# A change to a kernel

A Trainium2 kernel in raw Bass. Each change is traced through the code before it is run; then its result is given, and at the end why.

## The inputs

From the reference program:

~~~python
kernel_name = 'mk_vit_tower_cls_d1_tok_img768_r4_4b7ce9'
~~~

The reference program's inputs, by name, type and shape:

~~~text
x: float32 [64, 3, 224, 224]
cls_tok: float32 [1, 1, 192]
L0_tok_W_lin: float32 [192, 768]
L0_tok_b_lin: float32 [192]
L0_tok_cls_token: float32 [1, 192]
L0_attn_w_qkv: float32 [576, 192]
L0_attn_w_proj: float32 [192, 192]
L0_attn_b_proj: float32 [192]
L0_ffn_w_in: float32 [1024, 192]
L0_ffn_g_in: float32 [192]
L0_ffn_w_out: float32 [192, 512]
L0_ffn_g_out: float32 [512]
~~~

## The kernel

This version passes the check below. Parts that the changes do not touch are left out, as marked.

~~~python
from contextlib import ExitStack
import numpy as np
import concourse.bass as bass
from concourse import mybir
ALU = mybir.AluOpType
ACT = mybir.ActivationFunctionType
F32 = mybir.dt.float32
F32R = mybir.dt.float32r
BF16 = mybir.dt.bfloat16
AX = mybir.AxisListType
IMGS = 64
GRID = 14
PATCHES = GRID * GRID
TOKENS = PATCHES + 2
TT = TOKENS // 2
TILE = 128
TILES = IMGS * TOKENS // TILE
KDIM = 768
KC = KDIM // 128
D = 192
DC = D // 2
HEADS = 12
DH = D // HEADS
GROUPS = 3
PAIRS = HEADS // 2
QK = 2 * D
FF = 512
FC = FF // 128
LN_EPS = 1e-5
NORM_EPS = 1e-6
EPS_Q = 1e-5
MAGIC = 12582912.0
BANK = 512
XSLOT = 3
XPLACES = XSLOT * TOKENS
BBUF = 3
TBUF = 4
HRING = 16
XRING = 5 * TOKENS
QRING = 4 * TOKENS
ORING = 8 * TILE
def first_image(i):
    return TILE * i // TOKENS
def final_image(i):
    return (TILE * i + TILE - 1) // TOKENS
def final_tile(b):
    return (TOKENS * b + TOKENS - 1) // TILE
def half_steps():
    top, turn, soft, out = [], [], [], []
    for b in range(IMGS):
        for g in range(GROUPS):
            top.append(max(top[-1] + 1 if top else 0, 2 * (final_tile(b) + 2) + 2))
        turn.append(top[-1])
        for g in range(GROUPS):
            soft.append(max(soft[-1] + 1 if soft else 0, turn[-1] + 1))
        out.append(soft[-1] + 2)
    return top, turn, soft, out
MAX_AT, NMAX_AT, EXP_AT, OUT_AT = half_steps()
VALUE_AT = [EXP_AT[GROUPS * b] - 1 for b in range(IMGS)]
def projection_steps():
    steps = []
    for i in range(TILES):
        steps.append(max(steps[-1] + 1 if steps else 0, (OUT_AT[final_image(i)] + 1) // 2))
    return steps
PROJ_AT = projection_steps()
STEPS = PROJ_AT[-1] + 7
def tile_at(s):
    return [s] if 0 <= s < TILES else []
def at(when, s):
    return [when.index(s)] if s in when else []
def token_runs(i):
    runs, p = [], 0
    while p < TILE:
        half, at = divmod((TILE * i + p) % TOKENS, TT)
        n = min(TILE - p, TT - at)
        runs.append((p, half, at, n))
        p += n
    return runs
def beyond(i):
    return max(0, TILE * i % XPLACES + TILE - XPLACES)
def pieces(at, size, ring):
    at %= ring
    n = min(size, ring - at)
    return [(at, 0, n)] + ([(0, n, size - n)] if n < size else [])
def copies(stretches, size, ring):
    return np.cumsum([len(pieces(size * n, size, ring)) for n in range(stretches)]).tolist()
X_COPIES = copies(TILES, TILE, XRING)
Q_COPIES = copies(TILES, TILE, QRING)
O_COPIES = copies(IMGS, TOKENS, ORING)
MARGINS = np.cumsum([beyond(i) > 2 for i in range(TILES)]).tolist()
def runs_loaded(i, ring):
    return sum(len(token_runs(n)) for n in range(i % ring, i + 1, ring))
def build(nc, ins, out):
    (x_d, wlin_d, bias_d, wqkv_d, wproj_d, bproj_d, win_d, wout_d, gin_d, gout_d,
     cos_d, sin_d, ident_d, onehot_d) = ins
    out_rows = out.rearrange("a n d -> (a n) d")
    with ExitStack() as ctx:
        def sb(name, shape, dt=F32):
            return ctx.enter_context(nc.sbuf_tensor(name, shape, dt))
        def pb(name, shape, dt=F32):
            return ctx.enter_context(nc.psum_tensor(name, shape, dt))
        def sem(name):
            return ctx.enter_context(nc.semaphore(name))
        wlin = sb("wlin", [128, KC, D])
        wqkv = sb("wqkv", [DC, 2, 3 * D])
        wproj = sb("wproj", [DC + 1, 2, D])
        win = sb("win", [DC, 2, 2 * FF])
        wout = sb("wout", [128, FC, D])
        winq = sb("winq", [DC, 2, 2 * FF], BF16)
        woutq = sb("woutq", [128, FC, D], BF16)
        gin = sb("gin", [128, D])
        gout = sb("gout", [128, FF])
        ident = sb("ident", [128, 128])
        onehotf = sb("onehotf", [128, GROUPS, TT])
        onehot = sb("onehot", [128, GROUPS, TT], F32R)
        ones = sb("ones", [128, 128])
        mhalf = sb("mhalf", [128, 1])
        wabs = sb("wabs", [128, 2])
        wmean = sb("wmean", [128, 2])
        wscale = sb("wscale", [128, 2])
        wstep = sb("wstep", [128, 2])
# ... lines 122 to 127 left out
        qk = sb("qk", [128, 2, QK])
        ropec = sb("ropec", [128, QK])
        ropes = sb("ropes", [128, QK])
        qkp = sb("qkp", [128, 2, 2 * HEADS, 2 * DH])
        qkT = sb("qkT", [128, 2 * GROUPS, QRING])
        qkTr = sb("qkTr", [128, 2 * GROUPS, QRING], F32R)
        nmax = sb("nmax", [TT, 2, 2, 128])
        nmaxT = sb("nmaxT", [128, TOKENS], F32R)
        vaug = sb("vaug", [TT, 2, 2, HEADS, 32])
        prob = sb("prob", [TT, 2, HEADS, TOKENS])
        osb = sb("osb", [128, 2, GROUPS, TOKENS])
        rden = sb("rden", [TT, 2, HEADS])
        on = sb("on", [TT, 2, D])
        onT = sb("onT", [DC + 1, 2, ORING])
        st1 = sb("st1", [128, TBUF, 6])
        mv1 = sb("mv1", [128, TBUF, 2])
# ... lines 144 to 176 left out
        score = pb("score", [128, 4, BANK])
        turn = pb("turn", [128, 4, BANK])
        loaded_embed = sem("loaded_embed")
        loaded_attn = sem("loaded_attn")
        loaded_ffn = sem("loaded_ffn")
        setup_pool = sem("setup_pool")
        setup_dve = sem("setup_dve")
# ... lines 184 to 203 left out
        qkT_copied = sem("qkT_copied")
        qkT_rounded = sem("qkT_rounded")
        maxin_ready = sem("maxin_ready")
        max_done = sem("max_done")
        nmaxT_ready = sem("nmaxT_ready")
        nmaxT_copied = sem("nmaxT_copied")
        st_ready = sem("st_ready")
        exp_done = sem("exp_done")
        v_ready = sem("v_ready")
        v_copied = sem("v_copied")
        pv_ready = sem("pv_ready")
        o_copied = sem("o_copied")
        oT_ready = sem("oT_ready")
# ... lines 217 to 238 left out
        qy = sem("qy")
        yr_ready = sem("yr_ready")
        yiT_ready = sem("yiT_ready")
        yiT_copied = sem("yiT_copied")
        ffout_ready = sem("ffout_ready")
        out_ready = sem("out_ready")
        SETUP_POOL = 6
        ATTN_LOADS = 16 * 8
        FFN_LOADS = 16 * 6
        SUM_STEP = 5
        bank_of = {}
        block = ctx.enter_context(nc.Block())
        @block.sync
        def _(sp):
            def load(b):
                if b >= XSLOT:
                    sp.wait_ge(embedded, final_tile(b - XSLOT) + 1)
                at = TOKENS * (b % XSLOT)
                sp.dma_start(xp[:, :, at + TOKENS - PATCHES:at + TOKENS], x_d[b, :, :, :])\
                    .then_inc(x_loaded[b % XSLOT], 16)
            def load_margin(i):
                if MARGINS[i] > 1:
                    sp.wait_ge(embedded, MARGINS.index(MARGINS[i] - 1) + 1)
                n = beyond(i) - (TOKENS - PATCHES)
                at = XPLACES + TOKENS - PATCHES
                sp.dma_start(xp[:, :, at:at + n], x_d[final_image(i), :, :, 0:n]).then_inc(margin_loaded, 16)
            def load_bias(i):
                if i >= BBUF:
                    sp.wait_ge(h_ready, i - BBUF + 1)
                for p, half, at, n in token_runs(i):
                    sp.dma_start(bias[p:p + n, i % BBUF, :], bias_d[at:at + n, half, :])\
                        .then_inc(bias_loaded[i % BBUF], 16)
            def load_rope(i):
                if i >= TBUF:
                    sp.wait_ge(rope_done, i - TBUF + 1)
                for p, half, at, n in token_runs(i):
                    for k, table in ((0, cos_d), (1, sin_d)):
                        sp.dma_start(rope[p:p + n, i % TBUF, k, :], table[at:at + n, half, D:D + DH])\
                            .then_inc(rope_loaded[i % TBUF], 16)
            def store(i):
                sp.wait_ge(out_ready, i + 1)
                if i >= TBUF:
                    sp.wait_ge(stored[i % TBUF], 16 * (i // TBUF))
                sp.dma_start(out_rows[TILE * i:TILE * (i + 1), :], h[:, i % HRING, :]).then_inc(stored[i % TBUF], 16)
            load(0)
            sp.dma_start(wlin[...], wlin_d).then_inc(loaded_embed, 16)
            load_bias(0)
            load(1)
            load_bias(1)
            for t, d in ((ident, ident_d), (wqkv, wqkv_d), (wproj[0:DC, :, :], wproj_d),
                         (wproj[DC:DC + 1, 1, :], bproj_d[0:1, :])):
                sp.dma_start(t[...], d).then_inc(loaded_attn, 16)
            for r in range(4):
                sp.dma_start(onehotf[32 * r:32 * r + GROUPS, :, :], onehot_d[0:GROUPS, 0:GROUPS, :])\
                    .then_inc(loaded_attn, 16)
            load_rope(0)
            load_rope(1)
            load(2)
            for t, d in ((win, win_d), (wout, wout_d)):
                sp.dma_start(t[...], d).then_inc(loaded_ffn, 16)
            for t, d in ((gin, gin_d), (gout, gout_d)):
                sp.dma_start(t[0:TT, :], d).then_inc(loaded_ffn, 16)
                sp.dma_start(t[TT:128, :], d[0:128 - TT, :]).then_inc(loaded_ffn, 16)
            for s in range(STEPS):
                for i in tile_at(s + 1):
                    if beyond(i) > TOKENS - PATCHES:
                        load_margin(i)
                    if i > 1:
                        load_bias(i)
                for b in range(IMGS - XSLOT):
                    if final_tile(b) == s - 1:
                        load(b + XSLOT)
                for i in tile_at(s):
                    if i > 1:
                        load_rope(i)
                for i in at(PROJ_AT, s - 6):
                    store(i)
            for p in range(TBUF):
                sp.wait_ge(stored[p], 16 * len(range(p, TILES, TBUF)))
        @block.tensor
        def _(pe):
            last_turn = [0] * 4
            freed_by = [None] * 4
            def take(use, size, freed, count):
                k = min(range(5 - size), key=lambda n: (max(last_turn[n:n + size]), sum(last_turn[n:n + size])))
                for n in range(k, k + size):
                    if freed_by[n] is not None:
                        pe.wait_ge(*freed_by[n])
                    freed_by[n] = (freed, count)
                    last_turn[n] = len(bank_of) + 1
                bank_of[use] = k
                return k
            def take_score(freed, count):
                if score_freed[0] is not None:
                    pe.wait_ge(*score_freed[0])
                score_freed[0] = (freed, count)
            score_freed = [None]
            def weight_sums():
                pe.wait_ge(setup_dve, 7)
                k = take("win", 1, weights_ready, 1)
                pe.matmul(turn[:, k, 0:1], ones[0:DC, :], wabs[0:DC, 0:1], start=True, stop=True).then_inc(wsum_ready, 1)
                k = take("wout", 1, weights_ready, 2)
                pe.matmul(turn[:, k, 0:1], ones[:, :], wabs[:, 1:2], start=True, stop=True).then_inc(wsum_ready, 1)
            def embed(i):
                if i == 0:
                    pe.wait_ge(loaded_embed, 16)
                    pe.wait_ge(x_zeroed, XSLOT + 1)
                for b in range(first_image(i), final_image(i) + 1):
# ... lines 347 to 351 left out
                for c in range(KC):
                    last = pe.matmul(turn[:, k, 0:D], xp[:, c, place:place + TILE], wlin[:, c, :],
                                     start=(c == 0), stop=(c == KC - 1))
                last.then_inc(embedded, 1)
            def transpose_xn(i):
                if i == 0:
                    pe.wait_ge(loaded_attn, ATTN_LOADS)
                pe.wait_ge(xn_ready, i + 1)
                k = take(("xnT", i), 1, xT_copied, X_COPIES[i])
                for c in range(2):
                    last = pe.transpose(turn[0:DC, k, c * TILE:(c + 1) * TILE], xn[:, i % 2, c * DC:(c + 1) * DC],
                                        ident[:, :])
                last.then_inc(xnT_ready, 1)
            def project_qk(i):
                pe.wait_ge(xT_copied, X_COPIES[i])
                k = take(("qk", i), 1, qk_copied, i + 1)
                place = TILE * i % XRING
                for c in range(2):
                    last = pe.matmul(turn[:, k, 0:QK], xT[:, c, place:place + TILE], wqkv[:, c, 0:QK],
                                     start=(c == 0), stop=(c == 1))
                last.then_inc(qk_ready, 1)
            def transpose_qk(i):
                pe.wait_ge(rope_done, i + 1)
                k = take(("qkT", i), 2, qkT_copied, Q_COPIES[i])
                for side in range(2):
                    for g in range(GROUPS):
                        head = side * HEADS + 4 * g
                        last = pe.transpose(turn[:, k + side, g * TILE:(g + 1) * TILE],
                                            qkp[:, i % 2, head:head + 4, :].rearrange("p h d -> p (h d)"),
                                            ident[:, :])
                last.then_inc(qkT_ready, 1)
            def max_scores(n):
                b, g = divmod(n, GROUPS)
                pe.wait_ge(qkT_rounded, Q_COPIES[final_tile(b)])
                take_score(max_done, n + 1)
                place = TOKENS * b % QRING
                for t in range(2):
                    for r in range(4):
                        rows = slice(32 * r, 32 * r + DH)
                        last = pe.matmul(score[0:TT, r, t * TOKENS:(t + 1) * TOKENS],
                                         qkTr[rows, g, place + t * TT:place + (t + 1) * TT],
                                         qkTr[rows, GROUPS + g, place:place + TOKENS], start=True, stop=True)
                last.then_inc(maxin_ready, 1)
            def transpose_max(b):
                pe.wait_ge(max_done, 3 * b + 3)
                k = take(("nmaxT", b), 1, nmaxT_copied, b + 1)
                for t in range(2):
                    last = pe.transpose(turn[:, k, t * TT:(t + 1) * TT], nmax[:, b % 2, t, :], ident[0:TT, 0:TT])
                last.then_inc(nmaxT_ready, 1)
            def exp_scores(n):
                b, g = divmod(n, GROUPS)
                if n == 0:
                    pe.wait_ge(setup_dve, 5)
                pe.wait_ge(nmaxT_copied, b + 1)
                pe.wait_ge(qkT_copied, Q_COPIES[final_tile(b)])
                take_score(exp_done, n + 1)
                place = TOKENS * b % QRING
                for t in range(2):
                    for r in range(4):
                        pe.matmul(score[0:TT, r, t * TOKENS:(t + 1) * TOKENS], onehot[32 * r:32 * r + GROUPS, g, :],
                                  nmaxT[32 * r:32 * r + GROUPS, :], start=True, stop=False)
                    for r in range(4):
                        rows = slice(32 * r, 32 * r + DH)
                        last = pe.matmul(score[0:TT, r, t * TOKENS:(t + 1) * TOKENS],
                                         qkT[rows, GROUPS + g, place + t * TT:place + (t + 1) * TT],
                                         qkT[rows, g, place:place + TOKENS], start=False, stop=True)
                last.then_inc(st_ready, 1)
            def project_v(b):
                pe.wait_ge(xT_copied, X_COPIES[final_tile(b)])
                k = take(("v", b), 1, v_copied, b + 1)
                place = TOKENS * b % XRING
                for t in range(2):
                    for c in range(2):
                        last = pe.matmul(turn[0:TT, k, t * D:(t + 1) * D], xT[:, c, place + t * TT:place + (t + 1) * TT],
                                         wqkv[:, c, QK:3 * D], start=(c == 0), stop=(c == 1))
                last.then_inc(v_ready, 1)
            def weigh_values(n):
                b, g = divmod(n, GROUPS)
                pe.wait_ge(exp_done, n + 1)
                pe.wait_ge(v_copied, b + 1)
                k = take(("pv", n), 1, o_copied, n + 1)
                for t in range(2):
                    for r in range(4):
                        hd = 4 * g + r
                        last = pe.matmul(turn[32 * r:32 * r + 32, k, 0:TOKENS], vaug[:, b % 2, t, hd, :],
                                         prob[:, t, hd, :], start=(t == 0), stop=(t == 1), skip_group_check=True)
                last.then_inc(pv_ready, 1)
            def transpose_o(b):
                pe.wait_ge(o_copied, 3 * b + 3)
                k = take(("oT", b), 2, on_ready, b + 1)
                for t in range(2):
                    for g in range(GROUPS):
                        last = pe.transpose(turn[0:TT, k + t, g * 128:(g + 1) * 128], osb[:, b % 2, g, t * TT:(t + 1) * TT],
                                            ident[:, :])
                last.then_inc(oT_ready, 1)
            def transpose_on(b):
                pe.wait_ge(on_ready, b + 1)
                k = take(("onT", b), 1, onT_copied, O_COPIES[b])
                for c in range(2):
                    for t in range(2):
                        lo = c * TOKENS + t * TT
                        last = pe.transpose(turn[0:DC, k, lo:lo + TT], on[:, t, c * DC:(c + 1) * DC], ident[0:TT, 0:TT])
                last.then_inc(onT_ready, 1)
            def project_out(i):
                pe.wait_ge(onT_copied, O_COPIES[final_image(i)])
                k = take(("proj", i), 1, h2_ready, i + 1)
                place = TILE * i % ORING
                pe.matmul(turn[:, k, 0:D], onT[0:DC, 0, place:place + TILE], wproj[0:DC, 0, :], start=True, stop=False)
                pe.matmul(turn[:, k, 0:D], onT[:, 1, place:place + TILE], wproj[:, 1, :], start=False, stop=True)\
                    .then_inc(proj_ready, 1)
            def transpose_xr(i):
                pe.wait_ge(xr_ready, i + 1)
                k = take(("xiT", i), 1, xiT_copied, i + 1)
                for c in range(2):
                    last = pe.transpose(turn[0:DC, k, c * TILE:(c + 1) * TILE], xr[:, i % 2, c * DC:(c + 1) * DC],
                                        ident[:, :])
                last.then_inc(xiT_ready, 1)
            def ffn_in(i):
                if i == 0:
                    pe.wait_ge(weights_ready, 3)
                pe.wait_ge(xiT_copied, i + 1)
                k = take(("ffin", i), 2, y_ready, i + 1)
                for half in range(2):
                    for c in range(2):
                        last = pe.matmul(turn[:, k + half, :], xiT[:, i % TBUF, c, :],
                                         winq[:, c, half * FF:(half + 1) * FF], start=(c == 0), stop=(c == 1))
                last.then_inc(ffin_ready, 1)
            def transpose_yr(i):
                pe.wait_ge(yr_ready, i + 1)
                k = take(("yiT", i), 1, yiT_copied, i + 1)
                for c in range(FC):
                    last = pe.transpose(turn[:, k, c * TILE:(c + 1) * TILE], yr[:, i % 2, c * 128:(c + 1) * 128],
                                        ident[:, :])
                last.then_inc(yiT_ready, 1)
            def ffn_out(i):
                if i == 0:
                    pe.wait_ge(weights_ready, 4)
                pe.wait_ge(yiT_copied, i + 1)
                k = take(("ffout", i), 1, out_ready, i + 1)
                for c in range(FC):
                    last = pe.matmul(turn[:, k, 0:D], yiT[:, i % 2, c, :], woutq[:, c, :],
                                     start=(c == 0), stop=(c == FC - 1))
                last.then_inc(ffout_ready, 1)
            pe.wait_ge(setup_pool, SETUP_POOL)
            pe.wait_ge(setup_dve, 1)
            for s in range(STEPS):
                if s == SUM_STEP + 1:
# ... lines 499 to 546 left out
        def _(act):
            def copy_xT(i):
                act.wait_ge(xnT_ready, i + 1)
                over = (TILE * (i + 1) - 1 - XRING) // TOKENS
                if over >= 0:
                    act.wait_ge(v_ready, over + 1)
                src = turn[0:DC, bank_of["xnT", i], 0:2 * TILE].rearrange("p (c n) -> p c n", c=2)
                place = TILE * i % XRING
                act.activation(xT[:, :, place:place + TILE], src, ACT.Copy).then_inc(xT_copied, 1)
                for place, lo, n in pieces(TILE * i, TILE, XRING)[1:]:
                    act.activation(xT[:, :, place:place + n], src[:, :, lo:lo + n], ACT.Copy).then_inc(xT_copied, 1)
            def copy_qk(i):
                act.wait_ge(qk_ready, i + 1)
                if i >= 2:
                    act.wait_ge(rope_parts, 2 * (i - 1))
                act.activation(qk[:, i % 2, :], turn[:, bank_of["qk", i], 0:QK], ACT.Copy).then_inc(qk_copied, 1)
            def copy_qkT(i):
                act.wait_ge(qkT_ready, i + 1)
                over = (TILE * (i + 1) - 1 - QRING) // TOKENS
                if over >= 0:
                    act.wait_ge(st_ready, 3 * over + 3)
                k = bank_of["qkT", i]
                src = turn[:, k:k + 2, 0:GROUPS * TILE].rearrange("p a (g n) -> p a g n", g=GROUPS)
                for place, lo, n in pieces(TILE * i, TILE, QRING):
                    act.activation(qkT[:, :, place:place + n].rearrange("p (a g) n -> p a g n", a=2),
                                   src[:, :, :, lo:lo + n], ACT.Copy).then_inc(qkT_copied, 1)
            def copy_maxT(b):
                act.wait_ge(nmaxT_ready, b + 1)
                act.activation(nmaxT[:, :], turn[:, bank_of["nmaxT", b], 0:TOKENS], ACT.Copy).then_inc(nmaxT_copied, 1)
            def exps(n):
                b, g = divmod(n, GROUPS)
                act.wait_ge(st_ready, n + 1)
                if b >= 1:
                    act.wait_ge(pv_ready, n - GROUPS + 1)
                act.activation(prob[:, :, 4 * g:4 * g + 4, :].rearrange("p t r n -> p r t n"),
                               score[0:TT, :, 0:2 * TOKENS].rearrange("p r (t n) -> p r t n", t=2), ACT.Exp,
                               scale=DH ** -0.5).then_inc(exp_done, 1)
            def copy_v(b):
                act.wait_ge(v_ready, b + 1)
                if b >= 2:
                    act.wait_ge(pv_ready, 3 * (b - 1))
                act.activation(vaug[:, b % 2, :, :, 0:DH],
                               turn[0:TT, bank_of["v", b], 0:2 * D].rearrange("p (t h d) -> p t h d", t=2, d=DH),
                               ACT.Copy).then_inc(v_copied, 1)
            def copy_o(n):
                b, g = divmod(n, GROUPS)
                act.wait_ge(pv_ready, n + 1)
                if b >= 2:
                    act.wait_ge(oT_ready, b - 1)
                act.activation(osb[:, b % 2, g, :], turn[:, bank_of["pv", n], 0:TOKENS], ACT.Copy).then_inc(o_copied, 1)
            def copy_onT(b):
                act.wait_ge(onT_ready, b + 1)
                over = (TOKENS * (b + 1) - 1 - ORING) // TILE
                if over >= 0:
                    act.wait_ge(proj_ready, over + 1)
                src = turn[0:DC, bank_of["onT", b], 0:2 * TOKENS].rearrange("p (c n) -> p c n", c=2)
                for place, lo, n in pieces(TOKENS * b, TOKENS, ORING):
                    act.activation(onT[0:DC, :, place:place + n], src[:, :, lo:lo + n], ACT.Copy)\
                        .then_inc(onT_copied, 1)
            def copy_xiT(i):
                act.wait_ge(xiT_ready, i + 1)
                if i >= TBUF:
                    act.wait_ge(ffin_ready, i - TBUF + 1)
                act.activation(xiT[:, i % TBUF, :, :], turn[0:DC, bank_of["xiT", i], 0:2 * TILE].rearrange("p (c n) -> p c n", c=2),
                               ACT.Copy, bias=-MAGIC).then_inc(xiT_copied, 1)
            def tanh_gate(i):
                act.wait_ge(ffin_ready, i + 1)
                act.wait_ge(qx, 4 * i + 4)
                if i >= 2:
                    act.wait_ge(ag_ready, i - 1)
                act.activation(th[:, i % 2, :], turn[:, bank_of["ffin", i] + 1, :], ACT.Tanh, scale=fxh[:, i % TBUF:i % TBUF + 1])\
                    .then_inc(tanh_ready, 1)
            def sum_squares(i):
                act.wait_ge(y_ready, i + 1)
                if i >= 1:
                    act.wait_ge(ss_ready, i)
                act.activation(junk[:, :], y[:, i % 2, :], ACT.Square, accum_out=ss[:, i % TBUF:i % TBUF + 1])\
                    .then_inc(ss_ready, 1)
            def round_x(i):
                act.wait_ge(qx, 4 * i + 4)
                if i >= 2:
                    act.wait_ge(xiT_ready, i - 1)
                act.activation(xr[:, i % 2, :], u[:, i % TBUF, :], ACT.Copy, scale=sx[:, i % TBUF:i % TBUF + 1],
                               bias=MAGIC).then_inc(xr_ready, 1)
            def round_y(i):
                act.wait_ge(qy, 4 * i + 4)
                if i >= 2:
                    act.wait_ge(yiT_ready, i - 1)
                act.activation(yr[:, i % 2, :], yg[:, i % 2, :], ACT.Copy, scale=sy[:, i % TBUF:i % TBUF + 1],
                               bias=MAGIC).then_inc(yr_ready, 1)
            def copy_yiT(i):
                act.wait_ge(yiT_ready, i + 1)
                if i >= 2:
                    act.wait_ge(ffout_ready, i - 1)
                act.activation(yiT[:, i % 2, :, :], turn[:, bank_of["yiT", i], :].rearrange("p (c n) -> p c n", c=FC), ACT.Copy,
                               bias=-MAGIC).then_inc(yiT_copied, 1)
            act.wait_ge(setup_pool, SETUP_POOL)
            for s in range(STEPS):
                for i in at(PROJ_AT, s - 5):
                    round_y(i)
                for i in tile_at(s - 1):
                    copy_xT(i)
                for b in at(OUT_AT, 2 * s - 1):
# ... lines 650 to 678 left out
                for b in at(OUT_AT, 2 * s):
                    copy_onT(b)
                for i in at(PROJ_AT, s - 2):
                    sum_squares(i)
        @block.vector
        def _(dve):
            def copy_onehot():
                dve.wait_ge(loaded_attn, ATTN_LOADS)
                for r in range(4):
                    rows = slice(32 * r, 32 * r + GROUPS)
                    dve.tensor_copy(onehot[rows, :, :], onehotf[rows, :, :]).then_inc(setup_dve, 1)
            def sum_weights():
                dve.wait_ge(loaded_ffn, FFN_LOADS)
                dve.tensor_reduce(wabs[0:DC, 0:1], win[:, :, :], AX.XY, ALU.add, apply_absolute_value=True)\
                    .then_inc(setup_dve, 1)
                dve.tensor_reduce(wabs[:, 1:2], wout[:, :, :], AX.XY, ALU.add, apply_absolute_value=True)\
                    .then_inc(setup_dve, 1)
            def scale_weights():
                dve.wait_ge(wsum_ready, 2)
                dve.tensor_scalar(wmean[:, 0:1], turn[:, bank_of["win"], 0:1], 1.0 / (2 * FF * D), EPS_Q, ALU.mult,
                                  ALU.max).then_inc(weights_ready, 1)
                dve.tensor_scalar(wmean[:, 1:2], turn[:, bank_of["wout"], 0:1], 1.0 / (FF * D), EPS_Q, ALU.mult,
                                  ALU.max).then_inc(weights_ready, 1)
                dve.wait_ge(weights_ready, 2)
                dve.reciprocal(wscale[:, :], wmean[:, :]).then_inc(setup_dve, 1)
                dve.tensor_scalar(wstep[:, 0:1], wmean[:, 0:1], 0.5, None, ALU.mult).then_inc(setup_dve, 1)
                dve.tensor_scalar(wstep[:, 1:2], wmean[:, 1:2], 1.0, None, ALU.mult).then_inc(setup_dve, 1)
                dve.wait_ge(setup_dve, 10)
                dve.tensor_scalar(win[:, :, :], win[:, :, :], wscale[0:DC, 0:1], MAGIC, ALU.mult, ALU.add)\
                    .then_inc(setup_dve, 1)
            def round_win():
                dve.wait_ge(setup_dve, 11)
                dve.tensor_scalar(win[:, :, :], win[:, :, :], MAGIC + 1.0, MAGIC - 1.0, ALU.min, ALU.max)\
                    .then_inc(setup_dve, 1)
                dve.wait_ge(setup_dve, 12)
                dve.tensor_scalar(winq[:, :, :], win[:, :, :], MAGIC, None, ALU.subtract).then_inc(weights_ready, 1)
            def round_wout():
                dve.tensor_scalar(wout[:, :, :], wout[:, :, :], wscale[:, 1:2], MAGIC, ALU.mult, ALU.add)\
                    .then_inc(setup_dve, 1)
                dve.wait_ge(setup_dve, 13)
                dve.tensor_scalar(wout[:, :, :], wout[:, :, :], MAGIC + 1.0, MAGIC - 1.0, ALU.min, ALU.max)\
                    .then_inc(setup_dve, 1)
                dve.wait_ge(setup_dve, 14)
                dve.tensor_scalar(woutq[:, :, :], wout[:, :, :], MAGIC, None, ALU.subtract).then_inc(weights_ready, 1)
            def add_bias(i):
                dve.wait_ge(embedded, i + 1)
                dve.wait_ge(bias_loaded[i % BBUF], 16 * runs_loaded(i, BBUF))
                if i >= HRING:
                    dve.wait_ge(stored[i % TBUF], 16 * ((i - HRING) // TBUF + 1))
                dve.tensor_tensor(h[:, i % HRING, :], turn[:, bank_of["embed", i], 0:D], bias[:, i % BBUF, :], ALU.add).then_inc(h_ready, 1)
            def stats(i, entered, st, mv, done):
                dve.wait_ge(entered, i + 1)
                dve.bn_stats(st[:, i % TBUF, :], h[:, i % HRING, :]).then_inc(done, 1)
                dve.wait_ge(done, 2 * i + 1)
                dve.bn_aggr(mv[:, i % TBUF, :], st[:, i % TBUF, :]).then_inc(done, 1)
            def row_max(n):
                b, g = divmod(n, GROUPS)
                dve.wait_ge(maxin_ready, n + 1)
                if b >= 2:
                    dve.wait_ge(nmaxT_ready, b - 1)
                dve.tensor_reduce(nmax[:, b % 2, :, :].rearrange("p t (r j) -> p r t j", r=4)[:, :, :, g],
                                  score[0:TT, :, 0:2 * TOKENS].rearrange("p r (t n) -> p r t n", t=2),
                                  AX.X, ALU.max, negate=True).then_inc(max_done, 1)
            def normalise(b):
                dve.wait_ge(oT_ready, b + 1)
                k = bank_of["oT", b]
                o = turn[0:TT, k:k + 2, 0:GROUPS * 128].rearrange("p t (h d) -> p t h d", d=32)
                dve.reciprocal(rden[:, :, :], o[:, :, :, DH]).then_inc(rden_ready, 1)
                dve.wait_ge(rden_ready, b + 1)
                if b >= 1:
                    dve.wait_ge(onT_ready, b)
                dve.tensor_tensor(on[:, :, :].rearrange("p t (h d) -> p t h d", d=DH), o[:, :, :, 0:DH],
                                  rden[:, :, :].unsqueeze(3).broadcast_to([TT, 2, HEADS, DH]),
                                  ALU.mult).then_inc(on_ready, 1)
            def residual(i):
                dve.wait_ge(proj_ready, i + 1)
                dve.tensor_tensor(h[:, i % HRING, :], turn[:, bank_of["proj", i], 0:D], h[:, i % HRING, :], ALU.add).then_inc(h2_ready, 1)
            def gain_x(i):
                dve.wait_ge(stats2, 2 * i + 2)
                if i >= TBUF:
                    dve.wait_ge(xr_ready, i - TBUF + 1)
                dve.scalar_tensor_tensor(out=u[:, i % TBUF, :], in0=h[:, i % HRING, :],
                                         scalar=mv2[:, i % TBUF, 0:1], in1=gin[:, :], op0=ALU.subtract,
                                         op1=ALU.mult).then_inc(u_ready, 1)
                dve.wait_ge(u_ready, i + 1)
                dve.tensor_reduce(amax[:, i % TBUF:i % TBUF + 1], u[:, i % TBUF, :], AX.X, ALU.max,
                                  apply_absolute_value=True).then_inc(amax_ready, 1)
            def quant_scalars(i, chain, top, norm, a, r, scale, step, unit):
                c = slice(i % TBUF, i % TBUF + 1)
                dve.tensor_scalar(a[:, c], top[:, c], norm[:, c], EPS_Q, ALU.mult, ALU.max).then_inc(chain, 1)
                dve.wait_ge(chain, 4 * i + 1)
                dve.reciprocal(r[:, c], a[:, c]).then_inc(chain, 1)
                dve.tensor_scalar(step[:, c], a[:, c], unit, 1.0 / 127.0, ALU.mult, ALU.mult).then_inc(chain, 1)
                dve.wait_ge(chain, 4 * i + 2)
                dve.tensor_scalar(scale[:, c], norm[:, c], r[:, c], 127.0, ALU.mult, ALU.mult).then_inc(chain, 1)
            def quant_x(i):
                dve.wait_ge(amax_ready, i + 1)
                dve.wait_ge(norm2, 2 * i + 2)
                if i >= TBUF:
                    dve.wait_ge(norm3, 5 * (i - TBUF) + 1)
                quant_scalars(i, qx, amax, rstd2, ax, rx, sx, fxh, wstep[:, 0:1])
            def gated(i):
                dve.wait_ge(tanh_ready, i + 1)
                dve.scalar_tensor_tensor(out=ag[:, i % 2, :], in0=th[:, i % 2, :], scalar=1.0, in1=turn[:, bank_of["ffin", i] + 1, :],
                                         op0=ALU.add, op1=ALU.mult).then_inc(ag_ready, 1)
                dve.wait_ge(ag_ready, i + 1)
                if i >= 2:
                    dve.wait_ge(ss_ready, i - 1)
                    dve.wait_ge(yg_ready, i - 1)
                dve.tensor_tensor(y[:, i % 2, :], ag[:, i % 2, :], turn[:, bank_of["ffin", i], :], ALU.mult).then_inc(y_ready, 1)
            def max_y(i):
                dve.wait_ge(yg_ready, i + 1)
                dve.tensor_reduce(amaxy[:, i % TBUF:i % TBUF + 1], yg[:, i % 2, :], AX.X, ALU.max,
                                  apply_absolute_value=True).then_inc(amaxy_ready, 1)
            def quant_y(i):
                dve.wait_ge(amaxy_ready, i + 1)
                dve.wait_ge(norm3, 5 * i + 5)
                quant_scalars(i, qy, amaxy, kap3, ay, ry, sy, fy, wstep[:, 1:2])
            def finish(i):
                dve.wait_ge(ffout_ready, i + 1)
                dve.wait_ge(qy, 4 * i + 4)
                dve.scalar_tensor_tensor(out=h[:, i % HRING, :], in0=turn[:, bank_of["ffout", i], 0:D],
                                         scalar=fy[:, i % TBUF:i % TBUF + 1], in1=h[:, i % HRING, :],
                                         op0=ALU.mult, op1=ALU.add).then_inc(out_ready, 1)
            for k in range(XSLOT + 1):
                dve.memset(xp[:, :, TOKENS * k:TOKENS * k + TOKENS - PATCHES], 0.0).then_inc(x_zeroed, 1)
            dve.memset(ones[:, :], 1.0).then_inc(setup_dve, 1)
            for s in range(STEPS):
                if s == 2:
                    copy_onehot()
                if s == SUM_STEP:
                    sum_weights()
                if s == SUM_STEP + 1:
                    scale_weights()
                if s == SUM_STEP + 2:
                    round_win()
# ... lines 815 to 841 left out
                for b in at(OUT_AT, 2 * s + 1):
                    normalise(b)
        @block.gpsimd
        def _(pool):
            pool.memset(vaug[:, :, :, :, DH + 1:32], 0.0).then_inc(setup_pool, 1)
            pool.memset(vaug[:, :, :, :, DH:DH + 1], 1.0).then_inc(setup_pool, 1)
            pool.memset(nmax[:, :, :, :], 0.0).then_inc(setup_pool, 1)
            pool.memset(qkp[:, :, :, DH:2 * DH], 0.0).then_inc(setup_pool, 1)
            pool.memset(mhalf[:, :], -0.5).then_inc(setup_pool, 1)
            pool.wait_ge(setup_pool, SETUP_POOL - 1)
            pool.memset(onT[DC:DC + 1, :, :], 1.0).then_inc(setup_pool, 1)
            pool.wait_ge(setup_pool, SETUP_POOL)
            def norm_x(i):
                c = slice(i % TBUF, i % TBUF + 1)
# ... lines 856 to 865 left out
            def rotate(i):
# ... lines 867 to 881 left out
                pool.tensor_tensor(qkp[:, i % 2, :, 0:DH], ropec[:, :].rearrange("p (h d) -> p h d", d=DH),
                                   ropes[:, :].rearrange("p (h d) -> p h d", d=DH), ALU.add).then_inc(rope_done, 1)
            def round_qkT(i):
                pool.wait_ge(qkT_copied, Q_COPIES[i])
                over = (TILE * (i + 1) - 1 - QRING) // TOKENS
                if over >= 0:
                    pool.wait_ge(maxin_ready, 3 * over + 3)
                for place, _, n in pieces(TILE * i, TILE, QRING):
                    pool.tensor_copy(qkTr[:, :, place:place + n], qkT[:, :, place:place + n]).then_inc(qkT_rounded, 1)
            def norm_factor(i):
                c = slice(i % TBUF, i % TBUF + 1)
                pool.wait_ge(stats2, 2 * i + 2)
                pool.tensor_scalar(ve2[:, c], mv2[:, i % TBUF, 1:2], 1.0 + NORM_EPS, LN_EPS * NORM_EPS,
                                   ALU.mult, ALU.add).then_inc(norm2, 1)
                pool.wait_ge(norm2, 2 * i + 1)
                pool.tensor_tensor(rstd2[:, c], ve2[:, c], mhalf[:, :], ALU.pow).then_inc(norm2, 1)
            def gain_y(i):
                pool.wait_ge(y_ready, i + 1)
                if i >= 2:
                    pool.wait_ge(yr_ready, i - 1)
                pool.tensor_tensor(yg[:, i % 2, :], y[:, i % 2, :], gout[:, :], ALU.mult).then_inc(yg_ready, 1)
            def norm_y(i):
                c = slice(i % TBUF, i % TBUF + 1)
# ... lines 905 to 928 left out
def rope_tables():
    inv = (np.float32(1.0) / np.float32(10000.0) ** (np.arange(0, DH, 2, dtype=np.float32) / np.float32(DH)))
    freq = np.arange(TOKENS, dtype=np.float32)[:, None] * inv.astype(np.float32)[None, :]
    freq = np.repeat(freq, 2, axis=-1)
    cos, sin = np.cos(freq), np.sin(freq)
    sin = sin * np.tile(np.array([-1.0, 1.0], np.float32), DH // 2)
    scale = np.float32(DH ** -0.5)
    both = [np.concatenate([np.tile(a * scale, (1, HEADS)), np.tile(a, (1, HEADS))], axis=1) for a in (cos, sin)]
    return [np.ascontiguousarray(a.reshape(2, TT, QK).transpose(1, 0, 2), np.float32) for a in both]
def kernel(x, cls_tok, L0_tok_W_lin, L0_tok_b_lin, L0_tok_cls_token, L0_attn_w_qkv, L0_attn_w_proj,
# ... lines 939 to 945 left out
    added = np.concatenate([np.asarray(cls_tok).reshape(1, D), np.asarray(L0_tok_cls_token).reshape(1, D),
                            np.broadcast_to(np.asarray(L0_tok_b_lin), (PATCHES, D))], axis=0)
    def chunks(w, rows):
        wt = np.asarray(w).T
        return wt.reshape(wt.shape[0] // rows, rows, wt.shape[1]).transpose(1, 0, 2)
    def row(v):
        return np.broadcast_to(np.asarray(v), (TT, v.shape[-1]))
    cos, sin = rope_tables()
    onehot = np.zeros((128, PAIRS, TT), np.float32)
# ... lines 955 to 974 left out
    ins = [nc.dram_tensor(k, v.shape, F32, kind="ExternalInput").ap() for k, v in arrays.items()]
    out = nc.dram_tensor("out", (IMGS, TOKENS, D), F32, kind="ExternalOutput").ap()
# ... lines 977 to 980 left out
~~~

## The check

Each version is built for the chip and then run in the instruction-level simulator with its race detector on. The run must end, and the outputs must be finite and agree with the reference within bounds. A version can fail by a data race, a semaphore race, a deadlock, NaN or inf, wrong values, a read of memory that it has not written, or a refusal by the build. The simulator fills memory that was never written with NaN and refuses most reads of bytes that still belong to an earlier tile.

## Change 1, to the kernel above

~~~diff
--- before.py
+++ after.py
@@ -33,7 +33,7 @@
 BANK = 512
 XSLOT = 3
 XPLACES = XSLOT * TOKENS
-BBUF = 3
+BBUF = 4
 TBUF = 4
 HRING = 16
 XRING = 5 * TOKENS
@@ -52,7 +52,7 @@
             top.append(max(top[-1] + 1 if top else 0, 2 * (final_tile(b) + 2) + 2))
         turn.append(top[-1])
         for g in range(GROUPS):
-            soft.append(max(soft[-1] + 1 if soft else 0, turn[-1] + 1))
+            soft.append(max(soft[-1] + 1 if soft else 0, turn[-1] + 2))
         out.append(soft[-1] + 2)
     return top, turn, soft, out
 MAX_AT, NMAX_AT, EXP_AT, OUT_AT = half_steps()
@@ -60,7 +60,7 @@
 def projection_steps():
     steps = []
     for i in range(TILES):
-        steps.append(max(steps[-1] + 1 if steps else 0, (OUT_AT[final_image(i)] + 1) // 2))
+        steps.append(max(steps[-1] + 1 if steps else 0, OUT_AT[final_image(i)] // 2 + 1))
     return steps
 PROJ_AT = projection_steps()
 STEPS = PROJ_AT[-1] + 7
@@ -111,8 +111,6 @@
         gin = sb("gin", [128, D])
         gout = sb("gout", [128, FF])
         ident = sb("ident", [128, 128])
-        onehotf = sb("onehotf", [128, GROUPS, TT])
-        onehot = sb("onehot", [128, GROUPS, TT], F32R)
         ones = sb("ones", [128, 128])
         mhalf = sb("mhalf", [128, 1])
         wabs = sb("wabs", [128, 2])
@@ -131,8 +129,8 @@
         qkp = sb("qkp", [128, 2, 2 * HEADS, 2 * DH])
         qkT = sb("qkT", [128, 2 * GROUPS, QRING])
         qkTr = sb("qkTr", [128, 2 * GROUPS, QRING], F32R)
-        nmax = sb("nmax", [TT, 2, 2, 128])
-        nmaxT = sb("nmaxT", [128, TOKENS], F32R)
+        nmax = sb("nmax", [TT, 2, 2, HEADS])
+        nmaxT = sb("nmaxT", [HEADS, 2, TOKENS])
         vaug = sb("vaug", [TT, 2, 2, HEADS, 32])
         prob = sb("prob", [TT, 2, HEADS, TOKENS])
         osb = sb("osb", [128, 2, GROUPS, TOKENS])
@@ -207,6 +205,7 @@
         max_done = sem("max_done")
         nmaxT_ready = sem("nmaxT_ready")
         nmaxT_copied = sem("nmaxT_copied")
+        nmax_placed = sem("nmax_placed")
         st_ready = sem("st_ready")
         exp_done = sem("exp_done")
         v_ready = sem("v_ready")
@@ -242,8 +241,8 @@
         yiT_copied = sem("yiT_copied")
         ffout_ready = sem("ffout_ready")
         out_ready = sem("out_ready")
-        SETUP_POOL = 6
-        ATTN_LOADS = 16 * 8
+        SETUP_POOL = 7
+        ATTN_LOADS = 16 * 4
         FFN_LOADS = 16 * 6
         SUM_STEP = 5
         bank_of = {}
@@ -275,44 +274,43 @@
                     for k, table in ((0, cos_d), (1, sin_d)):
                         sp.dma_start(rope[p:p + n, i % TBUF, k, :], table[at:at + n, half, D:D + DH])\
                             .then_inc(rope_loaded[i % TBUF], 16)
+            def place_max(b):
+                sp.wait_ge(nmaxT_copied, b + 1)
+                place = TOKENS * b % QRING
+                for g in range(GROUPS):
+                    sp.dma_start(qkT[DH:128:32, g, place:place + TOKENS], nmaxT[4 * g:4 * g + 4, b % 2, :])\
+                        .then_inc(nmax_placed, 16)
             def store(i):
                 sp.wait_ge(out_ready, i + 1)
                 if i >= TBUF:
                     sp.wait_ge(stored[i % TBUF], 16 * (i // TBUF))
                 sp.dma_start(out_rows[TILE * i:TILE * (i + 1), :], h[:, i % HRING, :]).then_inc(stored[i % TBUF], 16)
             load(0)
-            sp.dma_start(wlin[...], wlin_d).then_inc(loaded_embed, 16)
             load_bias(0)
             load(1)
-            load_bias(1)
-            for t, d in ((ident, ident_d), (wqkv, wqkv_d), (wproj[0:DC, :, :], wproj_d),
-                         (wproj[DC:DC + 1, 1, :], bproj_d[0:1, :])):
-                sp.dma_start(t[...], d).then_inc(loaded_attn, 16)
-            for r in range(4):
-                sp.dma_start(onehotf[32 * r:32 * r + GROUPS, :, :], onehot_d[0:GROUPS, 0:GROUPS, :])\
-                    .then_inc(loaded_attn, 16)
-            load_rope(0)
-            load_rope(1)
+            for i in range(1, BBUF):
+                load_bias(i)
+            for i in range(TBUF):
+                load_rope(i)
             load(2)
-            for t, d in ((win, win_d), (wout, wout_d)):
-                sp.dma_start(t[...], d).then_inc(loaded_ffn, 16)
-            for t, d in ((gin, gin_d), (gout, gout_d)):
-                sp.dma_start(t[0:TT, :], d).then_inc(loaded_ffn, 16)
-                sp.dma_start(t[TT:128, :], d[0:128 - TT, :]).then_inc(loaded_ffn, 16)
             for s in range(STEPS):
                 for i in tile_at(s + 1):
                     if beyond(i) > TOKENS - PATCHES:
                         load_margin(i)
-                    if i > 1:
+                    if i >= BBUF:
                         load_bias(i)
                 for b in range(IMGS - XSLOT):
                     if final_tile(b) == s - 1:
                         load(b + XSLOT)
                 for i in tile_at(s):
-                    if i > 1:
+                    if i >= TBUF:
                         load_rope(i)
                 for i in at(PROJ_AT, s - 6):
                     store(i)
+                for b in at(NMAX_AT, 2 * s):
+                    place_max(b)
+                for b in at(NMAX_AT, 2 * s + 1):
+                    place_max(b)
             for p in range(TBUF):
                 sp.wait_ge(stored[p], 16 * len(range(p, TILES, TBUF)))
         @block.tensor
@@ -334,7 +332,7 @@
                 score_freed[0] = (freed, count)
             score_freed = [None]
             def weight_sums():
-                pe.wait_ge(setup_dve, 7)
+                pe.wait_ge(setup_dve, 3)
                 k = take("win", 1, weights_ready, 1)
                 pe.matmul(turn[:, k, 0:1], ones[0:DC, :], wabs[0:DC, 0:1], start=True, stop=True).then_inc(wsum_ready, 1)
                 k = take("wout", 1, weights_ready, 2)
@@ -396,25 +394,20 @@
                 pe.wait_ge(max_done, 3 * b + 3)
                 k = take(("nmaxT", b), 1, nmaxT_copied, b + 1)
                 for t in range(2):
-                    last = pe.transpose(turn[:, k, t * TT:(t + 1) * TT], nmax[:, b % 2, t, :], ident[0:TT, 0:TT])
+                    last = pe.transpose(turn[0:HEADS, k, t * TT:(t + 1) * TT], nmax[:, b % 2, t, :], ident[0:TT, 0:TT])
                 last.then_inc(nmaxT_ready, 1)
             def exp_scores(n):
                 b, g = divmod(n, GROUPS)
-                if n == 0:
-                    pe.wait_ge(setup_dve, 5)
-                pe.wait_ge(nmaxT_copied, b + 1)
+                pe.wait_ge(nmax_placed, 16 * GROUPS * (b + 1))
                 pe.wait_ge(qkT_copied, Q_COPIES[final_tile(b)])
                 take_score(exp_done, n + 1)
                 place = TOKENS * b % QRING
                 for t in range(2):
                     for r in range(4):
-                        pe.matmul(score[0:TT, r, t * TOKENS:(t + 1) * TOKENS], onehot[32 * r:32 * r + GROUPS, g, :],
-                                  nmaxT[32 * r:32 * r + GROUPS, :], start=True, stop=False)
-                    for r in range(4):
-                        rows = slice(32 * r, 32 * r + DH)
+                        rows = slice(32 * r, 32 * r + DH + 1)
                         last = pe.matmul(score[0:TT, r, t * TOKENS:(t + 1) * TOKENS],
                                          qkT[rows, GROUPS + g, place + t * TT:place + (t + 1) * TT],
-                                         qkT[rows, g, place:place + TOKENS], start=False, stop=True)
+                                         qkT[rows, g, place:place + TOKENS], start=True, stop=True)
                 last.then_inc(st_ready, 1)
             def project_v(b):
                 pe.wait_ge(xT_copied, X_COPIES[final_tile(b)])
@@ -572,7 +565,9 @@
                                    src[:, :, :, lo:lo + n], ACT.Copy).then_inc(qkT_copied, 1)
             def copy_maxT(b):
                 act.wait_ge(nmaxT_ready, b + 1)
-                act.activation(nmaxT[:, :], turn[:, bank_of["nmaxT", b], 0:TOKENS], ACT.Copy).then_inc(nmaxT_copied, 1)
+                if b >= 2:
+                    act.wait_ge(nmax_placed, 16 * GROUPS * (b - 1))
+                act.activation(nmaxT[:, b % 2, :], turn[0:HEADS, bank_of["nmaxT", b], 0:TOKENS], ACT.Copy).then_inc(nmaxT_copied, 1)
             def exps(n):
                 b, g = divmod(n, GROUPS)
                 act.wait_ge(st_ready, n + 1)
@@ -640,6 +635,15 @@
                     act.wait_ge(ffout_ready, i - 1)
                 act.activation(yiT[:, i % 2, :, :], turn[:, bank_of["yiT", i], :].rearrange("p (c n) -> p c n", c=FC), ACT.Copy,
                                bias=-MAGIC).then_inc(yiT_copied, 1)
+            act.dma_start(wlin[...], wlin_d).then_inc(loaded_embed, 16)
+            for t, d in ((ident, ident_d), (wqkv, wqkv_d), (wproj[0:DC, :, :], wproj_d),
+                         (wproj[DC:DC + 1, 1, :], bproj_d[0:1, :])):
+                act.dma_start(t[...], d).then_inc(loaded_attn, 16)
+            for t, d in ((win, win_d), (wout, wout_d)):
+                act.dma_start(t[...], d).then_inc(loaded_ffn, 16)
+            for t, d in ((gin, gin_d), (gout, gout_d)):
+                act.dma_start(t[0:TT, :], d).then_inc(loaded_ffn, 16)
+                act.dma_start(t[TT:128, :], d[0:128 - TT, :]).then_inc(loaded_ffn, 16)
             act.wait_ge(setup_pool, SETUP_POOL)
             for s in range(STEPS):
                 for i in at(PROJ_AT, s - 5):
@@ -682,11 +686,6 @@
                     sum_squares(i)
         @block.vector
         def _(dve):
-            def copy_onehot():
-                dve.wait_ge(loaded_attn, ATTN_LOADS)
-                for r in range(4):
-                    rows = slice(32 * r, 32 * r + GROUPS)
-                    dve.tensor_copy(onehot[rows, :, :], onehotf[rows, :, :]).then_inc(setup_dve, 1)
             def sum_weights():
                 dve.wait_ge(loaded_ffn, FFN_LOADS)
                 dve.tensor_reduce(wabs[0:DC, 0:1], win[:, :, :], AX.XY, ALU.add, apply_absolute_value=True)\
@@ -703,22 +702,22 @@
                 dve.reciprocal(wscale[:, :], wmean[:, :]).then_inc(setup_dve, 1)
                 dve.tensor_scalar(wstep[:, 0:1], wmean[:, 0:1], 0.5, None, ALU.mult).then_inc(setup_dve, 1)
                 dve.tensor_scalar(wstep[:, 1:2], wmean[:, 1:2], 1.0, None, ALU.mult).then_inc(setup_dve, 1)
-                dve.wait_ge(setup_dve, 10)
+                dve.wait_ge(setup_dve, 6)
                 dve.tensor_scalar(win[:, :, :], win[:, :, :], wscale[0:DC, 0:1], MAGIC, ALU.mult, ALU.add)\
                     .then_inc(setup_dve, 1)
             def round_win():
-                dve.wait_ge(setup_dve, 11)
+                dve.wait_ge(setup_dve, 7)
                 dve.tensor_scalar(win[:, :, :], win[:, :, :], MAGIC + 1.0, MAGIC - 1.0, ALU.min, ALU.max)\
                     .then_inc(setup_dve, 1)
-                dve.wait_ge(setup_dve, 12)
+                dve.wait_ge(setup_dve, 8)
                 dve.tensor_scalar(winq[:, :, :], win[:, :, :], MAGIC, None, ALU.subtract).then_inc(weights_ready, 1)
             def round_wout():
                 dve.tensor_scalar(wout[:, :, :], wout[:, :, :], wscale[:, 1:2], MAGIC, ALU.mult, ALU.add)\
                     .then_inc(setup_dve, 1)
-                dve.wait_ge(setup_dve, 13)
+                dve.wait_ge(setup_dve, 9)
                 dve.tensor_scalar(wout[:, :, :], wout[:, :, :], MAGIC + 1.0, MAGIC - 1.0, ALU.min, ALU.max)\
                     .then_inc(setup_dve, 1)
-                dve.wait_ge(setup_dve, 14)
+                dve.wait_ge(setup_dve, 10)
                 dve.tensor_scalar(woutq[:, :, :], wout[:, :, :], MAGIC, None, ALU.subtract).then_inc(weights_ready, 1)
             def add_bias(i):
                 dve.wait_ge(embedded, i + 1)
@@ -736,7 +735,7 @@
                 dve.wait_ge(maxin_ready, n + 1)
                 if b >= 2:
                     dve.wait_ge(nmaxT_ready, b - 1)
-                dve.tensor_reduce(nmax[:, b % 2, :, :].rearrange("p t (r j) -> p r t j", r=4)[:, :, :, g],
+                dve.tensor_reduce(nmax[:, b % 2, :, 4 * g:4 * g + 4].rearrange("p t r -> p r t"),
                                   score[0:TT, :, 0:2 * TOKENS].rearrange("p r (t n) -> p r t n", t=2),
                                   AX.X, ALU.max, negate=True).then_inc(max_done, 1)
             def normalise(b):
@@ -804,8 +803,6 @@
                 dve.memset(xp[:, :, TOKENS * k:TOKENS * k + TOKENS - PATCHES], 0.0).then_inc(x_zeroed, 1)
             dve.memset(ones[:, :], 1.0).then_inc(setup_dve, 1)
             for s in range(STEPS):
-                if s == 2:
-                    copy_onehot()
                 if s == SUM_STEP:
                     sum_weights()
                 if s == SUM_STEP + 1:
@@ -845,8 +842,9 @@
         def _(pool):
             pool.memset(vaug[:, :, :, :, DH + 1:32], 0.0).then_inc(setup_pool, 1)
             pool.memset(vaug[:, :, :, :, DH:DH + 1], 1.0).then_inc(setup_pool, 1)
-            pool.memset(nmax[:, :, :, :], 0.0).then_inc(setup_pool, 1)
-            pool.memset(qkp[:, :, :, DH:2 * DH], 0.0).then_inc(setup_pool, 1)
+            pool.memset(qkp[:, :, 0:HEADS, DH:2 * DH], 0.0).then_inc(setup_pool, 1)
+            pool.memset(qkp[:, :, HEADS:2 * HEADS, DH + 1:2 * DH], 0.0).then_inc(setup_pool, 1)
+            pool.memset(qkp[:, :, HEADS:2 * HEADS, DH:DH + 1], 1.0).then_inc(setup_pool, 1)
             pool.memset(mhalf[:, :], -0.5).then_inc(setup_pool, 1)
             pool.wait_ge(setup_pool, SETUP_POOL - 1)
             pool.memset(onT[DC:DC + 1, :, :], 1.0).then_inc(setup_pool, 1)
~~~

### Trace

1. The diff, in order:
- BBUF 3 to 4: `bias`, `bias_loaded`.
- Softmax half steps start at `turn + 2`; PROJ_AT becomes `OUT // 2 + 1`.
- `onehotf` and `onehot` removed; `nmax` is [99,2,2,12]; `nmaxT` is fp32 [12,2,198].
- New semaphore `nmax_placed`; SETUP_POOL 7; ATTN_LOADS 64.
- SP: new `place_max`, longer bias and rope prologue; constant loads move to the ACT queue.
- PE: `setup_dve` wait 3, 12-row max transpose, 17-row exp matmul.
- ACT: `copy_maxT` waits on `nmax_placed`.
- DVE: `copy_onehot` removed, waits lowered by 4, new `row_max` output pattern.
- Pool: `nmax` memset removed, `qkp` memset split in three.

2. Bias and rope rings. The prologue loads biases 0..3 and ropes 0..3; the loop loads i >= 4. Bias 4 waits h_ready >= 1 and reuses slot 0. `runs_loaded(i, 4)` sums tiles i%4, i%4+4, and so on, matching the per-slot increments. The last tile, 98, uses slot 2 after h_ready 95. No count is off.

3. Setup counts. DVE: ones 1, sums 3, reciprocal and two steps 6, win 7, clamp 8, wout 9, clamp 10. The new waits 3, 6, 7, 8, 9, 10 agree. Pool: two on vaug, three on qkp, one on mhalf make 6; `SETUP_POOL - 1` is 6 and onT makes 7. ACT issues four attention loads (64) and six FFN loads (96). These are full-total waits. `copy_onehot` takes its own wait with it.

4. Does anything read unwritten `nmax` bytes without the memset? `row_max` writes `4 * g:4 * g + 4` for g = 0, 1, 2 and both t, which is all 12 columns. The transpose waits max_done 3b+3. Output dims p,r,t match the reduced input p,r,t. `nmaxT[:, b % 2, :]` is filled from turn[0:12], 198 columns, before the DMA. Every byte has a writer.

5. Is the arithmetic the same? Column 4g+r of nmax is head 4g+r. The transpose puts it on partition 4g+r. The DMA `qkT[DH:128:32, g, ...] <- nmaxT[4g:4g+4]` sends it to partition 32r+16 (16, 48, 80, 112) on the query side. Key-side qkp column DH is 1.0, so key row 32r+16 is 1.0. The 17-row product is q·k + 1·(-max[query]), as the one-hot form gave. `rotate` writes the columns `0:DH` in its printed line, leaving the 1.0 alone. `max_scores` reads 16 rows only. Rows 96..112 fit; the four r write four different banks.

6. Operand legality. The stepped partition is dim 0 of a DMA, with contiguous 198-element runs. Both sides are fp32, so SP needs no cast. Places are 0, 198, 396, 594, each ending by 792. SBUF shrinks: onehots free 2376 bytes, bias adds 768, nmaxT adds 792, and nmax shrinks too.

7. Does the DMA race with Pool's `round_qkT`, which reads all partitions? The chain is: qkT_rounded >= Q_COPIES[final_tile(b)], max_scores, max_done, transpose_max, nmaxT_copied, SP. Rounding of image b's columns has ended. A later `copy_qkT` over them waits `st_ready >= 3 * over + 3`, behind exp_scores, behind nmax_placed. Ordered on both sides.

8. Can image b+1's increments meet `nmax_placed >= 48(b+1)`? The first exp of b falls at turn_b+2, and turn_{b+1} is at least turn_b+3. On that half-step order, PE waits for 48(b+1) before transpose_max(b+1), so place_max(b+1) cannot be in flight yet. The loop lines that realise the order on PE are left out. `copy_maxT(2)` waits 48, so slot 0 has been read; `copy_maxT(63)` waits 48·62. The shared semaphore holds under that order.

9. Schedule numbers. Image 0: final_tile 1, MAX 8,9,10, turn 10, EXP 12,13,14, OUT 16, PROJ 9. Image 1: final_tile 3, MAX 12..14, EXP 16..18, OUT 20, PROJ[1] = 11. Since each PROJ is at least the previous plus one, and final_tile of an image is at most its first tile plus 2, PROJ[i] = i+10 from tile 1 on; it was i+9. A backlog of 1 half step in MAX does not alter `OUT // 2 + 1` beyond that.

10. Does SP block itself on place_max? Exp in half 2s or 2s+1 needs turn at 2s-2 or 2s-1 or earlier, so SP work of step s-1. In SP step s, place_max follows that step's loads and store. Its wait leads back to max work of step s, fed by tiles loaded earlier. No cycle in the printed lines.

11. Does HRING = 16 still suffice? `add_bias(n)` waits for store(n-16). The store of tile i is issued at SP step PROJ+6 = i+16, thus step n; it used to be n-1. The store waits `out_ready`. If DVE runs add_bias(n) before finish(n-16), both at step n, this is a deadlock. If finish comes first or a step earlier, it only stalls. DVE's loop is left out, and so is PE's place for ffn_out. ACT puts its oldest work, `round_y` at s-5, first, which gives finish room to be early. The question stays open.

12. QRING = 4 images. `copy_qkT(i)` waits exps of `over` with final_tile(over) at most i-4. In the tight case the offset is 59..103, the previous final_tile increment was 2, and backlog is 0. Its last exp is at 2(i-4)+12 = 2i+4, the first half of step i+2. MAX_AT's `final_tile + 2` suggests copy_qkT(i) is in step i+2 too. Before, it was 2i+3. PE can reach that exp without this copy unless an earlier `take` in the step wants its banks; those lines are left out. Again tighter, not shown closed to progress.

13. XRING and ORING. copy_xT(i), step i+1, waits project_v of an image with final_tile at most i-6, done by step i-1. copy_onT(b), about step final_tile+7, waits for proj of tile at most final_tile-8, at step final_tile+2 or so. Both have room. With OUT odd = 2s-1, `OUT // 2 + 1` gives step s, that of copy_onT, as before; with OUT even the projection is now a step later.

14. Weighing. Values, counts, legality and the new DMA's ordering hold. The riskiest new access is the DMA into `qkT[DH:128:32, ...]`, closed by `sp.wait_ge(nmaxT_copied, b + 1)` before it and `pe.wait_ge(nmax_placed, 16 * GROUPS * (b + 1))` after. What remains is a possible deadlock on the h ring or qkT ring, each a step tighter, resting on unprinted order. The forecast is a pass, with deadlock as the main alternative.

Verdict before the run: it passes the check (chance of passing: 66 in 100).

### Result

The version passed the check.

## Why change 1 passed

A near version deadlocked:

~~~text
DeadlockException: Deadlock detected!
simulate(): machine quiescent with 8 timeline(s) still parked — deadlock:
  Core 0: PE waits for ACT, ACT waits for PE.
  Core 0: PE is stuck at I-2025 (EventSemaphore, just before kernel.py:452): onT_copied (Sem153) is 0 and must be >= 1. ACT I-14726 (Activation, kernel.py:599) would add 1, but comes 10 instructions after I-14711, where ACT is stuck; 75 more instructions would add to it.
  Core 0: ACT is stuck at I-14711 (EventSemaphore, just before kernel.py:564): qkT_ready (Sem135) is 6 and must be >= 7. PE I-2046 (Matmult, kernel.py:377) would add 1, but comes 18 instructions after I-2025, where PE is stuck; 92 more instructions would add to it.
[cut]
~~~

From that version to this one:

~~~diff
--- before.py
+++ after.py
@@ -61,5 +61,5 @@
     steps = []
     for i in range(TILES):
-        steps.append(max(steps[-1] + 1 if steps else 0, (OUT_AT[final_image(i)] + 1) // 2))
+        steps.append(max(steps[-1] + 1 if steps else 0, OUT_AT[final_image(i)] // 2 + 1))
     return steps
 PROJ_AT = projection_steps()
~~~

The place most easily broken is the order between `project_out` on PE and `copy_onT` on ACT, once `turn[-1] + 2` moves image 0's OUT_AT from 15 to 16. ACT reaches an even OUT_AT only in `for b in at(OUT_AT, 2 * s): copy_onT(b)`, late in step 8.

The near version keeps `(OUT_AT[final_image(i)] + 1) // 2`, which is 8 for tile 0, so `project_out(0)` falls in the same step. The message shows PE stuck for onT_copied >= 1. ACT's copy lies behind its wait for qkT_ready >= 7, the wait of `copy_qkT(6)`. The transpose that would add it comes 18 instructions after PE's stuck wait. Each in-order stream holds what the other needs.

`OUT_AT[final_image(i)] // 2 + 1` gives 9, one step after the copy. For an odd OUT_AT both formulas agree, and ACT's `2 * s - 1` loop runs earlier in its step.

In the starting kernel OUT_AT[0] is 15 and the early loop served it. Image 2 there has an even OUT_AT, 22, giving 11, but `steps[-1] + 1` pushes PROJ_AT[3] to 12.

The deciding rule comes from the code's per-step order together with the message: a wait must not precede, on its own stream, work its producer needs first.

On a chip. No chip run of this version is shown, and a pass in the simulator leaves that open.

The trace in hindsight. The forecast was right. Step 13 came nearest to the deciding place: "with OUT even the projection is now a step later". It treated this as a side remark, never saying that the old step would close a cycle through copy_qkT, and step 14 named the new DMA as riskiest instead. Step 9 had the needed numbers, OUT 16 and PROJ 9, without setting them against copy_onT in step 8. Steps 11 and 12 left the h ring and the qkT ring open on unprinted loop order; the pass settles both for the simulator. Step 8 also rested on PE order in left-out lines. The second danger named, a deadlock on either ring, is absent from the passing version.

To carry over. When a half-step schedule is shifted by one, recompute the parity of each producer's slot and check whether it moves from the early to the late part of a step while its consumer's rounded step stays put; then follow both in-order streams through that step.
